# A change to a kernel

A Trainium2 kernel in Tile. Each change is traced through the code before it is run; then its result is given, and at the end why.

## The inputs

From the reference program:

~~~python
kernel_name = 'mk_flamingo_gated_d1_seqx_r2_4d1db9'
~~~

The reference program's inputs, by name, type and shape:

~~~text
x: float32 [8, 512, 512]
ctx_1024: float32 [8, 512, 512]
g_xattn: float32 [1]
g_ffn: float32 [1]
L0_xattn_Wq: float32 [512, 512]
L0_xattn_bq: float32 [512]
L0_xattn_Wk: float32 [512, 512]
L0_xattn_bk: float32 [512]
L0_xattn_Wv: float32 [512, 512]
L0_xattn_bv: float32 [512]
L0_xattn_Wo: float32 [512, 512]
L0_xattn_bo: float32 [512]
L0_ffn_Wr: float32 [512, 8]
L0_ffn_br: float32 [8]
L0_ffn_W1: float32 [8, 512, 2048]
L0_ffn_b1: float32 [8, 2048]
L0_ffn_W2: float32 [8, 2048, 512]
L0_ffn_b2: float32 [8, 512]
~~~

## The kernel

This version passes the check below. Lines that stand in the diff are not repeated here, as marked.

~~~python
from contextlib import ExitStack
# ... lines 2 to 10 stand in the diff
AX = mybir.AxisListType
PSUM = bass.MemoryType.PSUM
DRAM = bass.MemoryType.DRAM
P = 128
B, S, D = 8, 512, 512
NH, HD = 16, 32
QH = P // HD
DC = D // P
TT = S // P
NT = B * TT
# ... lines 21 to 33 stand in the diff
    const = ctx.enter_context(tc.tile_pool(name="const", bufs=1))
    keep = ctx.enter_context(tc.tile_pool(name="keep", bufs=1))
    dram = ctx.enter_context(tc.tile_pool(name="dram", bufs=1, space=DRAM))
    ident = const.tile([P, P], F32, name="ident")
    make_identity(nc, ident)
    nhalf = const.tile([P, 1], F32, name="nhalf")
    nc.gpsimd.memset(nhalf, -0.5)
    def rows_of(ap, n, name):
# ... lines 42 to 51 stand in the diff
    nc.scalar.activation(tg_f, tg_f, AF.Tanh)
    br_c = const.tile([E, 1], F32, name="br_c")
# ... lines 54 to 59 stand in the diff
        probs = at.enter_context(tc.tile_pool(name="probs", bufs=2))
        small = at.enter_context(tc.tile_pool(name="small", bufs=4))
        ps_s = at.enter_context(tc.tile_pool(name="ps_s", bufs=2, space=PSUM))
        ps_t = at.enter_context(tc.tile_pool(name="ps_t", bufs=2, space=PSUM))
        ps_p = at.enter_context(tc.tile_pool(name="ps_p", bufs=1, space=PSUM))
        ps_o = at.enter_context(tc.tile_pool(name="ps_o", bufs=1, space=PSUM))
        x_in, ctx_t, xn_t, q_t, k_t, v_s, o_t = {}, {}, {}, {}, {}, {}, {}
        w = {}
        def load_w(n):
            w[n] = wts.tile([P, DC, D], F32, name=f"w{n}")
            nc.sync.dma_start(out=w[n], in_=a[f"W{n}_t"].rearrange("(c p) o -> p c o", p=P))
        def load_ctx(b):
            ctx_t[b] = acts.tile([P, DC, S], F32, tag="ctx_t", name=f"ctx_t{b}")
            nc.sync.dma_start(out=ctx_t[b], in_=a["ctx_t"][b].rearrange("(c p) s -> p c s", p=P))
        def load_x(b, j, use):
            t = acts.tile([P, D], F32, tag=f"x_{use}", name=f"x_{use}", bufs=4)
            nc.sync.dma_start(out=t, in_=a["x"][b, j * P : (j + 1) * P, :])
            x_in[use, b, j] = t
        def load_bias(n):
            t = wts.tile([P, DC], F32, name=f"b{n}")
            nc.sync.dma_start(out=t, in_=a[f"b{n}_t"])
            return t
        stat = {}
        def norm_stats(key, src):
            mv = small.tile([P, 2], F32, name="mv")
            st = small.tile([P, 6], F32, name="bnst")
            nc.vector.bn_stats(st, src)
            nc.vector.bn_aggr(mv, st)
            rstd = small.tile([P, 1], F32, name="rstd")
            nc.vector.tensor_scalar(rstd, mv[:, 1:2], EPS, None, ALU.add)
            nc.gpsimd.tensor_tensor(rstd, rstd, nhalf, ALU.pow)
            stat[key] = (src, mv, rstd)
        def norm_apply(key):
            src, mv, rstd = stat.pop(key)
            xn = probs.tile([P, D], F32, tag="xn", name="xn", bufs=3)
            nc.vector.tensor_scalar(xn, src, mv[:, 0:1], rstd, ALU.subtract, ALU.mult)
            return xn
        def turned(src):
            pt = ps_t.tile([P, DC, P], F32, tag="pt", name="pt")
            for c in range(DC):
                nc.tensor.transpose(pt[:, c, :], src[:, c * P : (c + 1) * P], ident)
            return pt
        rows_n = {}
        def ln1_stats(b, j):
            norm_stats((1, b, j), x_in.pop((1, b, j)))
        def ln1_apply(b, j):
            rows_n[1, b, j] = norm_apply((1, b, j))
        def ln1_turn(b, j):
            if j == 0:
                xn_t[b] = acts.tile([P, DC, S], F32, tag="xn_t", name=f"xn_t{b}")
            pt = turned(rows_n.pop((1, b, j)))
            nc.scalar.copy(xn_t[b][:, :, j * P : (j + 1) * P], pt)
        def ln2_stats(b, j):
            norm_stats((2, b, j), x_in[2, b, j])
# ... lines 114 to 121 stand in the diff
            pt = turned(rows_n.pop((2, b, j)))
            nc.scalar.copy(xt, pt)
            rows_n[3, b, j] = xt
        def route(b, j):
            t = b * TT + j
            xt = rows_n.pop((3, b, j))
            pl = ps_t.tile([P, P], F32, tag="pt", name="pl")
            for c in range(DC):
                nc.tensor.matmul(pl[:E, :], lhsT=wr[:, c, :], rhs=xt[:, c, :], start=(c == 0), stop=(c == DC - 1))
            lt = small.tile([E, P], F32, name="lt")
            nc.scalar.activation(lt, pl[:E, :], AF.Identity, bias=br_c)
            rows_n[4, b, j] = lt
# ... lines 134 to 142 stand in the diff
        def cols(i):
            return slice(i * P, (i + 1) * P)
        def proj_q(b, c):
            ps = group(lambda ic: w["q"][:, ic, cols(c)], lambda ic: xn_t[b][:, ic, :])
            q_t[b, c] = acts.tile([P, S], F32, tag="q_t", name="q_t")
            nc.scalar.activation(q_t[b, c], ps, AF.Identity, bias=bq[:, c : c + 1], scale=SCALE)
        def proj_k(b, c):
            ps = group(lambda ic: w["k"][:, ic, cols(c)], lambda ic: ctx_t[b][:, ic, :])
            k_t[b, c] = acts.tile([P, S], F32, tag="k_t", name="k_t")
            nc.scalar.activation(k_t[b, c], ps, AF.Identity, bias=bk[:, c : c + 1])
        def proj_v(b, j):
            if j == 0:
# ... lines 155 to 164 stand in the diff
            b, c, qc = u
            if qc == 0:
                sums[b, c] = small.tile([P, TT, QH], F32, name="sums", bufs=2)
            ps = [ps_s.tile([P, 2, S], F32, tag="s", name="s") for _ in range(2)]
            for i in range(QH):
                r = slice(i * HD, (i + 1) * HD)
                nc.tensor.matmul(
                    ps[i // 2][:, i % 2, :],
                    lhsT=q_t[b, c][r, cols(qc)],
                    rhs=k_t[b, c][r, :],
                    start=True,
                    stop=True,
                )
            nm = small.tile([P, QH], F32, name="nm")
            for i in range(2):
                nc.vector.tensor_reduce(nm[:, 2 * i : 2 * i + 2], ps[i], AX.X, ALU.max, negate=True)
            return ps, nm
        def soften(u, ps, nm):
            b, c, qc = u
            pr = probs.tile([P, QH, S], F32, tag="pr", name="pr")
            for i in range(QH):
                nc.scalar.activation(
                    pr[:, i, :],
                    ps[i // 2][:, i % 2, :],
                    AF.Exp,
                    bias=nm[:, i : i + 1],
                    accum_out=sums[b, c][:, qc, i : i + 1],
                )
            p_sb[u] = pr
        def turn_heads(u, heads, evict):
            b, c, qc = u
            if qc == 0 and heads[0] == 0:
                p_t[b, c] = [
                    probs.tile([P, TT, S], F32, tag=f"p_t{i}", name=f"p_t{i}", bufs=1) for i in range(QH)
                ]
            for i in heads:
                pt = turned(p_sb[u][:, i, :])
                evict(p_t[b, c][i][:, :, cols(qc)], pt)
        def weighted(b, c):
            if c == 0:
                o_t[b] = acts.tile([P, DC, S], F32, tag="o_t", name=f"o_t{b}")
            rc = small.tile([P, TT, QH], F32, name="rc", bufs=2)
            nc.vector.reciprocal(rc, sums.pop((b, c)))
            wide = small.tile([P, TT, QH, HD], F32, name="wide", bufs=1)
            nc.gpsimd.tensor_copy(wide, rc.unsqueeze(3).to_broadcast([P, TT, QH, HD]))
            po = ps_o.tile([P, S], F32, tag="po", name="po")
            pts = p_t.pop((b, c))
            for kc in range(TT):
                for i in range(QH):
                    h = QH * c + i
                    nc.tensor.matmul(
                        po[i * HD : (i + 1) * HD, :],
                        lhsT=v_s[b][:, kc, h * HD : (h + 1) * HD],
                        rhs=pts[i][:, kc, :],
                        start=(kc == 0),
                        stop=(kc == TT - 1),
                    )
            pt = ps_t.tile([P, TT, P], F32, tag="pt", name="pt_r")
            for qc in range(TT):
                nc.tensor.transpose(pt[:, qc, :], wide[:, qc, :, :].rearrange("p h d -> p (h d)"), ident)
            over = probs.tile([P, S], F32, tag="over", name="over", bufs=1)
            nc.scalar.copy(over, pt.rearrange("p c q -> p (c q)"))
            nc.vector.tensor_tensor(o_t[b][:, c, :], po, over, ALU.mult)
        def on_act(dst, src):
# ... lines 229 to 257 stand in the diff
            if qc == 0:
                if b + 1 < B and c == 0:
                    for j in range(2, TT):
                        load_x(b + 1, j, 1)
# ... lines 262 to 269 stand in the diff
            load_w("q")
            load_ctx(0)
            load_w("k")
            bq = load_bias("q")
            nc.vector.tensor_scalar(bq, bq, SCALE, None, ALU.mult)
            bk = load_bias("k")
            load_w("v")
            bv_b = wts.tile([P, D], F32, name="bv_b")
            nc.sync.dma_start(out=bv_b, in_=a["bv"].partition_broadcast(P))
            load_w("o")
            bo_b = wts.tile([P, D], F32, name="bo_b")
            nc.sync.dma_start(out=bo_b, in_=a["bo"].partition_broadcast(P))
            nc.vector.tensor_scalar(bo_b, bo_b, tg_x, None, ALU.mult)
            for j in range(TT):
                ln1_stats(0, j)
                ln1_apply(0, j)
                ln1_turn(0, j)
            load_ctx(1)
            for j in range(2):
                load_x(1, j, 1)
            proj_q(0, 0)
            proj_k(0, 0)
            units = [(b, c, qc) for b in range(B) for c in range(DC) for qc in range(TT)]
            soften(units[0], *scores(units[0]))
            for j in range(TT):
                proj_v(0, j)
# ... lines 296 to 302 stand in the diff
                if qc:
# ... lines 304 to 495 stand in the diff
                in_=xn_rows[:, :],
                in_offset=bass.IndirectOffsetOnAxis(ap=slots[:m, e, s : s + 1], axis=0),
# ... lines 498 to 526 stand in the diff
    for e in range(E):
        b2 = ex.tile([P, D], F32, tag="b2", name="b2")
        nc.sync.dma_start(out=b2, in_=a["b2"][e].partition_broadcast(P))
        acc = [ps_a.tile([P, D], F32, tag=f"acc{s}", name=f"acc{s}") for s in range(NST)]
        w1 = w2 = None
        pending = None
        def down(hc, h, w2):
            for s, m in enumerate(ROWS):
                nc.tensor.matmul(
                    acc[s][:m, :],
                    lhsT=h[:, s * P : s * P + m],
                    rhs=w2[:, hc % HG, :],
                    start=(hc == 0),
                    stop=(hc == HC - 1),
                )
        for hc in range(HC):
            if hc % HG == 0:
                g0 = hc * P
                w1 = wp.tile([P, DC, HG * P], F32, tag="w1", name="w1")
                nc.sync.dma_start(
                    out=w1, in_=a["W1"][e, :, g0 : g0 + HG * P].rearrange("(c p) h -> p c h", p=P)
                )
                w2 = wp.tile([P, HG, D], F32, tag="w2", name="w2")
# ... lines 550 to 559 stand in the diff
                        lhsT=w1[:, c, (hc % HG) * P : (hc % HG + 1) * P],
                        rhs=xg_t[e][:, c, cols],
                        start=(c == 0),
                        stop=(c == DC - 1),
                    )
                nc.scalar.activation(h[:, cols], ph, AF.Silu, bias=b1[:, e * HC + hc : e * HC + hc + 1])
            if pending is not None:
                down(*pending)
            pending = (hc, h, w2)
            if hc == HC // 2 and e + 1 < E:
                turn(e + 1)
                if e + 2 < E:
                    gather(e + 2)
        down(*pending)
# ... lines 574 to 595 stand in the diff
    from concourse.bass_utils import run_bass_kernel_spmd as run
    g = {k.removeprefix("L0_xattn_").removeprefix("L0_ffn_"): np.asarray(v) for k, v in inputs.items()}
    arrays = {
        "x": g["x"],
        "ctx_t": g["ctx_1024"].transpose(0, 2, 1),
        "g_xattn": g["g_xattn"],
        "g_ffn": g["g_ffn"],
        **{f"W{n}_t": g[f"W{n}"].T for n in "qkvo"},
        "bq_t": g["bq"].reshape(DC, P).T,
        "bk_t": g["bk"].reshape(DC, P).T,
        "bv": g["bv"],
        "bo": g["bo"],
        "Wr": g["Wr"],
        "br": g["br"],
        "W1": g["W1"],
        "b1_t": g["b1"].reshape(E * HC, P).T,
        "W2": g["W2"],
        "b2": g["b2"],
    }
    arrays = {f"in_{k}": np.ascontiguousarray(v) for k, v in arrays.items()}
    nc = bacc.Bacc("TRN2", target_bir_lowering=False, num_devices=1)
    aps = {
# ... lines 618 to 625 stand in the diff
~~~

## The check

Each version is built for the chip and then run in the instruction-level simulator with its race detector on. The run must end, and the outputs must be finite and agree with the reference within bounds. A version can fail by a data race, a semaphore race, a deadlock, NaN or inf, wrong values, a read of memory that it has not written, or a refusal by the build. The simulator fills memory that was never written with NaN and refuses most reads of bytes that still belong to an earlier tile. Tile gives a tile its slot at its first write; tiles of one tag take their slots in the order in which the code first writes them, while other ready work may be reordered; a deadlock over slots is found when the kernel is built.

## Change 1, to the kernel above

~~~diff
--- before.py
+++ after.py
@@ -2,9 +2,10 @@
 import concourse.bass as bass
 import concourse.tile as tile
 from concourse import mybir
-from concourse.masks import make_identity, make_upper_triangular
+from concourse.masks import make_identity
 from concourse._compat import with_exitstack
 F32 = mybir.dt.float32
+BF16 = mybir.dt.bfloat16
 I32 = mybir.dt.int32
 AF = mybir.ActivationFunctionType
 ALU = mybir.AluOpType
@@ -21,13 +22,14 @@
 E, HID = 8, 2048
 HC = HID // P
 CAP = 615
-CAPP = 624
-HALF = CAPP // 2
-ROWS = [P, P, P, P, CAPP - 4 * P]
+HALVES = [slice(0, 308), slice(308, CAP)]
+ROWS = [P, P, P, P, CAP - 4 * P]
 NST = len(ROWS)
 EPS = 1e-5
 SCALE = 1.0 / float(HD) ** 0.5
 TOP_BIT = 29
+TG = NT // 2
+NONE = 1024
 @with_exitstack
 def gated_block(ctx: ExitStack, tc: tile.TileContext, a: dict, out: bass.AP):
     nc = tc.nc
@@ -42,10 +44,10 @@
         t = const.tile([P, n], F32, name=name)
         nc.sync.dma_start(out=t, in_=ap.partition_broadcast(P))
         return t
-    logits = keep.tile([P, E, NT], F32, name="logits")
-    xn_rows = dram.tile([B * S, D], F32, name="xn_rows")
-    x1_rows = dram.tile([B * S, D], F32, name="x1_rows")
-    eo_rows = dram.tile([E * CAPP, D], F32, name="eo_rows")
+    logits = keep.tile([P, NT, E], F32, name="logits")
+    probs_e = keep.tile([P, NT, E], F32, name="probs_e")
+    gate = keep.tile([P, NT, E], F32, name="gate")
+    xn_rows = dram.tile([B * S + P, D + E], F32, name="xn_rows")
     tg_x = rows_of(a["g_xattn"], 1, "tg_x")
     nc.scalar.activation(tg_x, tg_x, AF.Tanh)
     tg_f = rows_of(a["g_ffn"], 1, "tg_f")
@@ -54,6 +56,78 @@
     nc.sync.dma_start(out=br_c, in_=a["br"].rearrange("(e o) -> e o", o=1))
     wr = const.tile([P, DC, E], F32, name="wr")
     nc.sync.dma_start(out=wr, in_=a["Wr"].rearrange("(c p) e -> p c e", p=P))
+    def iota(name, shape, pattern, base=0, per_row=0, dt=F32):
+        t = const.tile(shape, dt, name=name)
+        nc.gpsimd.iota(
+            t, pattern, base=base, channel_multiplier=per_row, allow_small_or_imprecise_dtypes=True
+        )
+        return t
+    e_m8 = iota("e_m8", [P, E], [[1, E]], base=-E)
+    e_m16 = iota("e_m16", [P, E], [[1, E]], base=-2 * E)
+    lane = iota("lane", [P, P], [[1, P]])
+    row_no = iota("row_no", [P, 1], [[0, 1]], per_row=1)
+    tile_no = iota("tile_no", [P, NST], [[1, NST]])
+    tok_tile = iota("tok_tile", [P, 2, TG], [[1, 2], [2, TG]])
+    spare = iota("spare", [P, 1], [[0, 1]], base=B * S, per_row=1)
+    spare_m = iota("spare_m", [P, 1], [[0, 1]], base=-B * S, per_row=-1)
+    at_r = iota("at_r", [P, P], [[0, P]], per_row=1, dt=I32)
+    at_c = iota("at_c", [P, P], [[1, P]], dt=I32)
+    same = const.tile([P, P], BF16, name="same")
+    before = const.tile([P, P], BF16, name="before")
+    nc.vector.tensor_tensor(before, at_r, at_c, ALU.is_lt)
+    for t in (at_r, at_c):
+        nc.vector.tensor_scalar(t, t, 4, None, ALU.logical_shift_right)
+    nc.vector.tensor_tensor(same, at_r, at_c, ALU.is_equal)
+    nc.vector.tensor_tensor(before, before, same, ALU.mult)
+    ones = const.tile([P, 2 * P], F32, name="ones")
+    nc.gpsimd.memset(ones, 1.0)
+    none = const.tile([P, D + E], F32, name="none")
+    nc.gpsimd.memset(none, 0.0)
+    nc.sync.dma_start(out=xn_rows[B * S :, :], in_=none)
+    nc.sync.dma_start(out=out[B * S :, :], in_=none[:, :D])
+    def choose_soft(pool, t0, t1):
+        n = t1 - t0
+        mx = pool.tile([P, n], F32, tag="mx", name="mx")
+        nc.vector.tensor_reduce(mx, logits[:, t0:t1, :], AX.X, ALU.max)
+        pr = probs_e[:, t0:t1, :]
+        nc.vector.tensor_tensor(
+            pr, logits[:, t0:t1, :], mx.unsqueeze(2).to_broadcast([P, n, E]), ALU.subtract
+        )
+        nc.scalar.activation(pr, pr, AF.Exp)
+    def choose(pool, t0, t1):
+        n = t1 - t0
+        shape = [P, n, E]
+        pr = probs_e[:, t0:t1, :]
+        sm = pool.tile([P, n], F32, tag="sm", name="sm")
+        nc.vector.tensor_reduce(sm, pr, AX.X, ALU.add)
+        nc.vector.reciprocal(sm, sm)
+        nc.vector.tensor_tensor(pr, pr, sm.unsqueeze(2).to_broadcast(shape), ALU.mult)
+        def largest(p, k):
+            m = pool.tile([P, n], F32, tag="m", name="m")
+            nc.vector.tensor_reduce(m, p, AX.X, ALU.max)
+            oh = pool.tile(shape, F32, tag=f"oh{k}", name=f"oh{k}")
+            nc.vector.tensor_tensor(oh, p, m.unsqueeze(2).to_broadcast(shape), ALU.is_equal)
+            nc.vector.scalar_tensor_tensor(
+                oh, oh, -float(E), e_m8.unsqueeze(1).to_broadcast(shape), ALU.mult, ALU.add
+            )
+            nc.vector.tensor_reduce(m, oh, AX.X, ALU.min)
+            nc.vector.tensor_tensor(
+                oh, e_m16.unsqueeze(1).to_broadcast(shape), m.unsqueeze(2).to_broadcast(shape), ALU.is_equal
+            )
+            return oh
+        oh0 = largest(pr, 0)
+        rest = pool.tile(shape, F32, tag="rest", name="rest")
+        nc.vector.scalar_tensor_tensor(rest, oh0, -2.0, pr, ALU.mult, ALU.add)
+        oh1 = largest(rest, 1)
+        g = gate[:, t0:t1, :]
+        nc.vector.tensor_tensor(oh0, oh0, oh1, ALU.add)
+        nc.vector.tensor_tensor(g, pr, oh0, ALU.mult)
+        nc.vector.scalar_tensor_tensor(g, oh0, -1.0, g, ALU.add, ALU.add)
+        weight = pool.tile(shape, F32, tag="weight", name="weight")
+        nc.gpsimd.tensor_scalar(weight, pr, tg_f, None, ALU.mult)
+        nc.sync.dma_start(
+            out=xn_rows[t0 * P : t1 * P, D:].rearrange("(j p) e -> p j e", p=P), in_=weight
+        )
     with ExitStack() as at:
         wts = at.enter_context(tc.tile_pool(name="wts", bufs=1))
         acts = at.enter_context(tc.tile_pool(name="acts", bufs=2))
@@ -114,8 +188,8 @@
         def ln2_apply(b, j):
             t = b * TT + j
             xn = norm_apply((2, b, j))
-            nc.sync.dma_start(out=x1_rows[t * P : (t + 1) * P, :], in_=x_in.pop((2, b, j)))
-            nc.sync.dma_start(out=xn_rows[t * P : (t + 1) * P, :], in_=xn)
+            nc.sync.dma_start(out=out[t * P : (t + 1) * P, :], in_=x_in.pop((2, b, j)))
+            nc.sync.dma_start(out=xn_rows[t * P : (t + 1) * P, :D], in_=xn)
             rows_n[2, b, j] = xn
         def ln2_turn(b, j):
             xt = probs.tile([P, DC, P], F32, tag="xn2_t", name="xn2_t")
@@ -134,9 +208,10 @@
         def route_turn(b, j):
             pl = ps_t.tile([P, E], F32, tag="pt", name="pl_t")
             nc.tensor.transpose(pl, rows_n.pop((4, b, j)), ident[:E, :E])
-            nc.vector.tensor_copy(logits[:, :, b * TT + j], pl)
-        def group(lhs, rhs):
-            ps = ps_p.tile([P, S], F32, tag="pj", name="pj")
+            nc.vector.tensor_copy(logits[:, b * TT + j, :], pl)
+        def group(lhs, rhs, ps=None):
+            if ps is None:
+                ps = ps_p.tile([P, S], F32, tag="pj", name="pj")
             for ic in range(DC):
                 nc.tensor.matmul(ps, lhsT=lhs(ic), rhs=rhs(ic), start=(ic == 0), stop=(ic == DC - 1))
             return ps
@@ -155,10 +230,12 @@
                 v_s[b] = acts.tile([P, TT, D], F32, tag="v_s", name=f"v_s{b}")
             ps = group(lambda ic: ctx_t[b][:, ic, cols(j)], lambda ic: w["v"][:, ic, :])
             nc.vector.tensor_tensor(v_s[b][:, j, :], ps, bv_b, ALU.add)
-        def proj_o(b, j):
+        def add_bo(b, j):
             x = x_in[2, b, j]
             nc.gpsimd.tensor_tensor(x, x, bo_b, ALU.add)
-            ps = group(lambda ic: o_t[b][:, ic, cols(j)], lambda ic: w["o"][:, ic, :])
+        def proj_o(b, j, ps=None):
+            x = x_in[2, b, j]
+            ps = group(lambda ic: o_t[b][:, ic, cols(j)], lambda ic: w["o"][:, ic, :], ps)
             nc.vector.scalar_tensor_tensor(x, ps, tg_x, x, ALU.mult, ALU.add)
         p_sb, p_t, sums, recips = {}, {}, {}, {}
         def scores(u):
@@ -229,29 +306,32 @@
             nc.scalar.copy(dst, src)
         def on_dve(dst, src):
             nc.vector.tensor_copy(dst, src)
-        def tasks(b, c, qc):
-            nb, nc_ = (b, c + 1) if c + 1 < DC else (b + 1, 0)
-            main, more = [], []
-            if qc == 0 and nb < B:
-                main.append((proj_q, nb, nc_))
-            if qc == 1 and nb < B:
-                main.append((proj_k, nb, nc_))
-            if qc == 2 and b + 1 < B:
-                main.append((proj_v, b + 1, c))
-            if qc == 3 and b > 0:
-                main.append((proj_o, b - 1, c))
+        NQ = B * DC
+        main, more = {}, {}
+        def put(table, q, qc, f, *args):
+            table.setdefault((q + qc // TT, qc % TT), []).append((f, *args))
+        def put_ln2(q, qc, b, j):
+            put(more, q - 1, qc, add_bo, b, j)
+            put(main, q, qc, proj_o, b, j)
+            for i, f in enumerate((ln2_stats, ln2_apply, ln2_turn, route, route_turn)):
+                put(more, q, qc + 1 + i, f, b, j)
+            if j == TT - 1:
+                put(more, q, qc + 7, choose_soft, small, b * TT, (b + 1) * TT)
+                put(more, q, qc + 9, choose, small, b * TT, (b + 1) * TT)
+        for q in range(NQ):
+            b, c = divmod(q, DC)
+            if q + 1 < NQ:
+                put(main, q, 0, proj_q, *divmod(q + 1, DC))
+                put(main, q, 1, proj_k, *divmod(q + 1, DC))
             if b + 1 < B:
-                for j in {0: (0,), 1: (1,), 2: (2, 3), 3: ()}[c]:
-                    step = (ln1_stats, ln1_apply, ln1_turn)
-                    if qc < 3:
-                        more.append((step[qc], b + 1, j))
-            pb, pc = (b, c - 1) if c else (b - 1, DC - 1)
-            if pb > 0:
-                more.append(((ln2_stats, ln2_apply, ln2_turn, route)[qc], pb - 1, pc))
-            ppb, ppc = (pb, pc - 1) if pc else (pb - 1, DC - 1)
-            if ppb > 0 and qc == 0:
-                more.append((route_turn, ppb - 1, ppc))
-            return main, more
+                put(main, q, 2, proj_v, b + 1, c)
+                for j in ((0,), (1,), (2, 3), ())[c]:
+                    for i, f in enumerate((ln1_stats, ln1_apply, ln1_turn)):
+                        put(more, q, i, f, b + 1, j)
+                if b:
+                    put_ln2(q, 3, b - 1, c)
+        for j in range(TT):
+            put_ln2(NQ - DC + j // 2, 2 + j % 2, B - 2, j)
         def loads(b, c, qc):
             if qc == 2 and c == 2 and b + 2 < B:
                 load_ctx(b + 2)
@@ -262,8 +342,15 @@
                 if b + 2 < B and c == 3:
                     for j in range(2):
                         load_x(b + 2, j, 1)
-                if b > 0:
-                    load_x(b - 1, c, 2)
+                if c == DC - 1:
+                    load_x(b, 0, 2)
+                    if b == B - 2:
+                        load_x(b, 1, 2)
+                elif b == B - 1 and c == 0:
+                    load_x(b - 1, 2, 2)
+                    load_x(b - 1, 3, 2)
+                elif 0 < b < B - 1:
+                    load_x(b - 1, c + 1, 2)
         with tc.manual_schedule():
             for j in range(TT):
                 load_x(0, j, 1)
@@ -296,7 +383,6 @@
             for n, u in enumerate(units):
                 b, c, qc = u
                 loads(b, c, qc)
-                main, more = tasks(b, c, qc)
                 nxt = units[n + 1] if n + 1 < len(units) else None
                 if nxt:
                     ps, nm = scores(nxt)
@@ -304,192 +390,155 @@
                     turn_heads(u, (0, 1), on_act)
                 if nxt:
                     soften(nxt, ps, nm)
-                for f, *args in main:
+                for f, *args in main.pop((n // TT, qc), ()):
                     f(*args)
                 if qc == 0:
                     if n:
                         weighted(*units[n - 1][:2])
                     turn_heads(u, (0, 1), on_act)
-                for f, *args in more:
+                for f, *args in more.pop((n // TT, qc), ()):
                     f(*args)
                 turn_heads(u, (2, 3), on_dve)
                 p_sb.pop(u)
-            weighted(B - 1, DC - 1)
-            ln2_stats(B - 2, DC - 1)
-            ln2_apply(B - 2, DC - 1)
-            ln2_turn(B - 2, DC - 1)
-            route_turn(B - 2, DC - 2)
-            route(B - 2, DC - 1)
+            last = B - 1
+            for j in range(1, TT):
+                load_x(last, j, 2)
             for j in range(TT):
-                load_x(B - 1, j, 2)
-            for j in range(TT + 2):
+                add_bo(last, j)
+            weighted(last, DC - 1)
+            for key in sorted(more):
+                for f, *args in more.pop(key):
+                    f(*args)
+            ps = [ps_s.tile([P, 2, S], F32, tag="s", name="s_o") for _ in range(2)]
+            for j in range(TT + 4):
                 if j < TT:
-                    proj_o(B - 1, j)
-                    ln2_stats(B - 1, j)
-                if 1 <= j <= TT:
-                    ln2_apply(B - 1, j - 1)
-                    ln2_turn(B - 1, j - 1)
-                if j == 1:
-                    route_turn(B - 2, DC - 1)
-                if j > 1:
-                    route(B - 1, j - 2)
-            for j in range(TT):
-                route_turn(B - 1, j)
+                    proj_o(last, j, ps[j // 2][:, j % 2, :])
+                    ln2_stats(last, j)
+                    if j:
+                        ln2_apply(last, j - 1)
+                        ln2_turn(last, j - 1)
+                elif j == TT:
+                    ln2_apply(last, TT - 1)
+                    ln2_turn(last, TT - 1)
+                if 2 <= j < TT + 2:
+                    route(last, j - 2)
+                if 3 <= j < TT + 3:
+                    route_turn(last, j - 3)
+            choose_soft(small, NT - TT, NT)
+            choose(small, NT - TT, NT)
     rt = ctx.enter_context(tc.tile_pool(name="rt", bufs=1))
     wp = ctx.enter_context(tc.tile_pool(name="wp", bufs=3))
     hot = ctx.enter_context(tc.tile_pool(name="hot", bufs=2))
     ex = ctx.enter_context(tc.tile_pool(name="ex", bufs=2))
     ps_h = ctx.enter_context(tc.tile_pool(name="ps_h", bufs=3, space=PSUM))
     ps_a = ctx.enter_context(tc.tile_pool(name="ps_a", bufs=1, space=PSUM))
-    full = [P, E, NT]
-    def over_e(t):
-        return t.unsqueeze(1).to_broadcast(full)
-    def over_t(t):
-        return t.unsqueeze(2).to_broadcast(full)
-    def by_token(t):
-        return t.rearrange("p e t -> p t e")
-    def flat(t):
-        return t.rearrange("p e t -> p (e t)")
-    def rtile(name, shape=None, dt=F32):
-        return rt.tile(full if shape is None else shape, dt, name=name)
+    def rtile(name, shape, dt=F32):
+        return rt.tile(shape, dt, name=name)
     tt, stt, ts = nc.vector.tensor_tensor, nc.vector.scalar_tensor_tensor, nc.vector.tensor_scalar
-    ones = rtile("ones", [P, P])
-    nc.gpsimd.memset(ones, 1.0)
-    before = rtile("before", [P, P])
-    make_upper_triangular(nc, before, val=1.0, diag=False)
-    e_m8 = rtile("e_m8")
-    nc.gpsimd.iota(
-        e_m8, [[1, E], [0, NT]], base=-E, channel_multiplier=0, allow_small_or_imprecise_dtypes=True
-    )
-    e_row = rtile("e_row")
-    nc.gpsimd.iota(
-        e_row, [[CAPP, E], [0, NT]], base=0, channel_multiplier=0, allow_small_or_imprecise_dtypes=True
-    )
-    tok = rtile("tok", [P, NT])
-    nc.gpsimd.iota(tok, [[P, NT]], base=0, channel_multiplier=1, allow_small_or_imprecise_dtypes=True)
-    lane = rtile("lane", [P, P])
-    nc.gpsimd.iota(lane, [[1, P]], base=0, channel_multiplier=0, allow_small_or_imprecise_dtypes=True)
-    tile_no = rtile("tile_no", [P, NST])
-    nc.gpsimd.iota(tile_no, [[1, NST]], base=1, channel_multiplier=0, allow_small_or_imprecise_dtypes=True)
-    carry = rtile("carry")
-    nc.gpsimd.memset(carry, 1.0)
-    nc.gpsimd.memset(carry[:, :, 0:1], 0.0)
-    bits = rtile("bits", [P, TOP_BIT + 1], I32)
-    for i in range(TOP_BIT + 1):
-        nc.gpsimd.memset(bits[:, i : i + 1], 1 << i)
     b1 = rtile("b1", [P, E * HC])
     nc.sync.dma_start(out=b1, in_=a["b1_t"])
-    mx = rtile("mx", [P, NT])
-    nc.vector.tensor_reduce(mx, by_token(logits), AX.X, ALU.max)
-    pr = rtile("pr_r")
-    tt(pr, logits, over_e(mx), ALU.subtract)
-    nc.scalar.activation(pr, pr, AF.Exp)
-    sm = rtile("sm", [P, NT])
-    nc.vector.tensor_reduce(sm, by_token(pr), AX.X, ALU.add)
-    nc.vector.reciprocal(sm, sm)
-    tt(pr, pr, over_e(sm), ALU.mult)
-    def largest(p, k):
-        m = rtile(f"m{k}", [P, NT])
-        nc.vector.tensor_reduce(m, by_token(p), AX.X, ALU.max)
-        oh = rtile(f"oh{k}")
-        tt(oh, p, over_e(m), ALU.is_equal)
-        stt(flat(oh), flat(oh), -float(E), flat(e_m8), ALU.mult, ALU.add)
-        first = rtile(f"first{k}", [P, NT])
-        nc.vector.tensor_reduce(first, by_token(oh), AX.X, ALU.min)
-        ts(first, first, float(E), None, ALU.add)
-        tt(oh, e_m8, over_e(first), ALU.is_equal)
-        return m, oh
-    m0, oh0 = largest(pr, 0)
-    rest = rtile("rest")
-    stt(flat(rest), flat(oh0), -2.0, flat(pr), ALU.mult, ALU.add)
-    m1, oh1 = largest(rest, 1)
-    gate = rtile("gate")
-    chosen = rtile("chosen")
-    tt(chosen, oh0, oh1, ALU.add)
-    tt(gate, pr, chosen, ALU.mult)
-    stt(flat(gate), flat(chosen), -1.0, flat(gate), ALU.add, ALU.add)
-    hits = rtile("hits")
-    def total(mask, name):
-        part = rt.tile([P, E], F32, tag="part", name="part")
-        nc.vector.tensor_reduce(part, mask, AX.X, ALU.add)
-        ps = ps_h.tile([P, E], F32, tag="ph", name=name)
-        nc.tensor.matmul(ps, lhsT=ones, rhs=part, start=True, stop=True)
-        return ps
-    thr = rtile("thr", [P, E], I32)
+    by_exp = rtile("by_exp", [P, 2 * P])
+    ps_g = ps_h.tile([P, 2, P], F32, tag="ph", name="ps_g")
+    for i in range(2):
+        g = rtile(f"gate{i}", [P, E, TG])
+        nc.vector.tensor_copy(g, gate.rearrange("p (u i) e -> p i e u", i=2)[:, i])
+        nc.tensor.transpose(ps_g[:, i, :], g.rearrange("p e u -> p (e u)"), ident)
+    nc.vector.tensor_copy(by_exp, ps_g.rearrange("p i l -> p (i l)"))
+    mask = rtile("mask", [P, 2 * P], BF16)
+    thr = rtile("thr", [P, 1], I32)
     nc.vector.memset(thr, 0)
-    cand = rtile("cand", [P, E], I32)
-    inc = rtile("inc", [P, E], I32)
+    cand = rtile("cand", [P, 1], I32)
+    nc.vector.memset(cand, 1 << TOP_BIT)
+    inc = rtile("inc", [P, 1], I32)
     for i in range(TOP_BIT, -1, -1):
-        tt(cand, thr, bits[:, i : i + 1].to_broadcast([P, E]), ALU.bitwise_or)
-        tt(hits, gate, over_t(cand.bitcast(F32)), ALU.is_ge)
-        cnt = total(hits, "cnt")
-        ts(inc, cnt, float(CAP), float(1 << i), ALU.is_ge, ALU.mult)
+        cnt = hot.tile([P, 1], BF16, tag="cnt", name="cnt")
+        with nc.allow_low_precision(reason="whole numbers up to 256"):
+            ts(mask, by_exp, cand.bitcast(F32), None, ALU.is_ge, ALU.add, accum_out=cnt)
+        ps = ps_h.tile([P, 1], F32, tag="ph", name="cnt_ps")
+        nc.tensor.matmul(ps, lhsT=same, rhs=cnt, start=True, stop=True)
+        ts(inc, ps, float(CAP), float(1 << i), ALU.is_ge, ALU.mult)
+        if i:
+            stt(cand, inc, 1 << (i - 1), thr, ALU.bitwise_or, ALU.bitwise_or)
         tt(thr, thr, inc, ALU.bitwise_or)
-    def places(mask, dst):
-        ps = ps_h.tile([P, 2, E * NT], F32, tag="ph", name="places")
-        nc.tensor.matmul(ps[:, 0, :], lhsT=before, rhs=flat(mask), start=True, stop=True)
-        nc.tensor.matmul(ps[:, 1, :], lhsT=ones, rhs=flat(mask), start=True, stop=True)
-        tot = rt.tile([P, E * NT], F32, tag="tot", name="tot")
-        nc.vector.tensor_copy(tot, ps[:, 1, :])
-        run = rt.tile([P, E * NT], F32, tag="run", name="run")
-        nc.vector.tensor_tensor_scan(run, flat(carry), tot, 0.0, ALU.mult, ALU.add)
-        tt(run, run, tot, ALU.subtract)
-        tt(flat(dst), ps[:, 0, :], run, ALU.add)
-    sel = rtile("sel")
-    ties = rtile("ties")
-    pos = rtile("pos")
-    need = rtile("need", [P, E])
-    tt(sel, gate, over_t(thr.bitcast(F32)), ALU.is_gt)
-    tt(ties, gate, over_t(thr.bitcast(F32)), ALU.is_equal)
-    above = total(sel, "above")
-    ts(need, above, -1.0, float(CAP), ALU.mult, ALU.add)
-    places(ties, pos)
-    tt(hits, pos, over_t(need), ALU.is_lt)
-    tt(ties, ties, hits, ALU.mult)
-    tt(sel, sel, ties, ALU.add)
-    places(sel, pos)
-    pos_i = rtile("pos_i", dt=I32)
-    nc.vector.tensor_copy(pos_i, pos)
-    lo_i = rtile("lo_i", dt=I32)
-    ts(lo_i, pos_i, P - 1, None, ALU.bitwise_and)
-    ts(pos_i, pos_i, 7, None, ALU.logical_shift_right)
-    lo = rtile("lo")
-    nc.vector.tensor_copy(lo, lo_i)
-    hi = rtile("hi")
-    nc.vector.tensor_copy(hi, pos_i)
-    stt(flat(hi), flat(hi), 1.0, flat(sel), ALU.add, ALU.mult)
+    above, ties = rtile("above", [P, 2 * P]), rtile("ties", [P, 2 * P])
+    tot = rtile("tot", [P, 2], BF16)
+    with nc.allow_low_precision(reason="whole numbers up to 256"):
+        ts(above, by_exp, thr.bitcast(F32), None, ALU.is_gt, ALU.add, accum_out=tot[:, 0:1])
+        ts(ties, by_exp, thr.bitcast(F32), None, ALU.is_equal, ALU.add, accum_out=tot[:, 1:2])
+    ps = ps_h.tile([P, 2], F32, tag="ph", name="off_ps")
+    nc.tensor.matmul(ps, lhsT=before, rhs=tot, start=True, stop=True)
+    ps_n = ps_h.tile([P, 1], F32, tag="ph", name="n_ps")
+    nc.tensor.matmul(ps_n, lhsT=same, rhs=tot[:, 0:1], start=True, stop=True)
+    run_a, run_t = rtile("run_a", [P, 2 * P]), rtile("run_t", [P, 2 * P])
+    nc.vector.tensor_tensor_scan(run_a, ones, above, 0.0, ALU.mult, ALU.add)
+    nc.vector.tensor_tensor_scan(run_t, ones, ties, 0.0, ALU.mult, ALU.add)
+    off = rtile("off", [P, 2])
+    ts(off, ps, -1.0 - NONE, None, ALU.add)
+    tt(off[:, 1:2], off[:, 1:2], ps_n, ALU.add)
+    stt(run_a, run_a, off[:, 0:1], above, ALU.add, ALU.mult)
+    ts(run_t, run_t, off[:, 1:2], None, ALU.add)
+    stt(ties, run_t, float(CAP - NONE), ties, ALU.is_lt, ALU.mult)
+    tt(run_t, run_t, ties, ALU.mult)
+    stt(run_a, run_a, float(NONE), run_t, ALU.add, ALU.add)
+    ps_b = ps_h.tile([P, 2, P], F32, tag="ph", name="ps_b")
+    for i in range(2):
+        nc.tensor.transpose(ps_b[:, i, :], run_a[:, i * P : (i + 1) * P], ident)
+    pos = rtile("pos", [P, 2, E, TG], I32)
+    flat_p = pos.rearrange("p i e u -> p (i e u)")
+    nc.vector.tensor_copy(flat_p, ps_b.rearrange("p i l -> p (i l)"))
+    lo, hi = rtile("lo", [P, 2, E, TG], I32), rtile("hi", [P, 2, E, TG], I32)
+    ts(lo.rearrange("p i e u -> p (i e u)"), flat_p, P - 1, None, ALU.bitwise_and)
+    ts(hi.rearrange("p i e u -> p (i e u)"), flat_p, 7, None, ALU.logical_shift_right)
     slots = rtile("slots", [P, E, NST], I32)
     def slot_tokens(e):
-        by_tile = hot.tile([P, NT, NST], F32, tag="by_tile", name="by_tile")
-        tt(
-            by_tile,
-            hi[:, e, :].unsqueeze(2).to_broadcast([P, NT, NST]),
-            tile_no.unsqueeze(1).to_broadcast([P, NT, NST]),
-            ALU.is_equal,
+        bt = hot.tile([P, 3, 2, TG, NST], BF16, tag="by_tile", name="by_tile")
+        shape = [P, TG, NST]
+        for i in range(2):
+            tt(
+                bt[:, 0, i],
+                hi[:, i, e, :].unsqueeze(2).to_broadcast(shape),
+                tile_no.unsqueeze(1).to_broadcast(shape),
+                ALU.is_equal,
+            )
+            tt(bt[:, 1, i], bt[:, 0, i], tok_tile[:, i, :].unsqueeze(2).to_broadcast(shape), ALU.mult)
+        ts(
+            bt[:, 2].rearrange("p i u s -> p (i u s)"),
+            bt[:, 0].rearrange("p i u s -> p (i u s)"),
+            row_no,
+            None,
+            ALU.mult,
         )
-        tt(by_tile, by_tile, tok.unsqueeze(2).to_broadcast([P, NT, NST]), ALU.mult)
-        ps = ps_h.tile([P, NST], F32, tag="ph", name="slot_ps")
-        step = NT // 4
+        ps = ps_h.tile([P, 3, NST], F32, tag="ph", name="slot_ps")
+        step = TG // 2
         for g in range(4):
-            by_lane = hot.tile([P, step, P], F32, tag="by_lane", name="by_lane")
+            i, u0 = g // 2, g % 2 * step
+            by_lane = hot.tile([P, step, P], BF16, tag="by_lane", name="by_lane")
             tt(
                 by_lane,
-                lo[:, e, g * step : (g + 1) * step].unsqueeze(2).to_broadcast([P, step, P]),
+                lo[:, i, e, u0 : u0 + step].unsqueeze(2).to_broadcast([P, step, P]),
                 lane.unsqueeze(1).to_broadcast([P, step, P]),
                 ALU.is_equal,
             )
             for j in range(step):
-                t = g * step + j
                 nc.tensor.matmul(
-                    ps, lhsT=by_lane[:, j, :], rhs=by_tile[:, t, :], start=(t == 0), stop=(t == NT - 1)
+                    ps,
+                    lhsT=by_lane[:, j, :],
+                    rhs=bt[:, :, i, u0 + j, :],
+                    start=(g == 0 and j == 0),
+                    stop=(g == 3 and j == step - 1),
                 )
-        nc.vector.tensor_copy(slots[:, e, :], ps)
-    xg, xg_t = {}, {}
+        at = hot.tile([P, 3, NST], F32, tag="at", name="at")
+        nc.vector.tensor_copy(at, ps)
+        tok = hot.tile([P, NST], F32, tag="tok", name="tok")
+        stt(tok, at[:, 1, :], float(P), at[:, 2, :], ALU.mult, ALU.add)
+        stt(tok, at[:, 0, :], spare_m, tok, ALU.mult, ALU.add)
+        ts(slots[:, e, :], tok, spare, None, ALU.add)
+    xg, xg_t, gates = {}, {}, {}
     def gather(e):
         slot_tokens(e)
         xg[e] = []
         for s, m in enumerate(ROWS):
-            t = ex.tile([P, D], F32, tag="xg", name="xg", bufs=NST)
+            t = ex.tile([P, D + E], F32, tag="xg", name="xg", bufs=NST)
             nc.gpsimd.indirect_dma_start(
                 out=t[:m, :],
                 out_offset=None,
@@ -498,29 +547,15 @@
             )
             xg[e].append(t)
     def turn(e):
-        xg_t[e] = ex.tile([P, DC, CAPP], F32, tag="xg_t", name="xg_t")
+        xg_t[e] = ex.tile([P, DC, CAP], F32, tag="xg_t", name="xg_t")
+        gates[e] = ex.tile([P, NST], F32, tag="gates", name="gates")
         for s, (t, m) in enumerate(zip(xg.pop(e), ROWS)):
             pt = ps_h.tile([P, DC, P], F32, tag="ph", name="pt_x")
             for c in range(DC):
                 nc.tensor.transpose(pt[:, c, :m], t[:m, c * P : (c + 1) * P], ident[:m, :m])
             nc.vector.tensor_copy(xg_t[e][:, :, s * P : s * P + m], pt[:, :, :m])
+            nc.gpsimd.tensor_copy(gates[e][:m, s : s + 1], t[:m, D + e : D + e + 1])
     gather(0)
-    pick = rtile("pick")
-    rows, gs = [], []
-    ts(pick, pos, float(CAP - 1), None, ALU.min)
-    tt(pick, pick, e_row, ALU.add)
-    for k, (oh, m) in enumerate(((oh0, m0), (oh1, m1))):
-        tt(hits, oh, pick, ALU.mult)
-        r = rtile(f"row{k}", [P, NT], I32)
-        with nc.allow_low_precision(reason="whole numbers"):
-            nc.vector.tensor_reduce(r, by_token(hits), AX.X, ALU.add)
-        tt(hits, oh, sel, ALU.mult)
-        g = rtile(f"gs{k}", [P, NT])
-        nc.vector.tensor_reduce(g, by_token(hits), AX.X, ALU.add)
-        tt(g, g, m, ALU.mult)
-        ts(g, g, tg_f, None, ALU.mult)
-        rows.append(r)
-        gs.append(g)
     turn(0)
     gather(1)
     HG = 4
@@ -550,10 +585,9 @@
                 nc.sync.dma_start(
                     out=w2, in_=a["W2"][e, g0 : g0 + HG * P, :].rearrange("(c p) d -> p c d", p=P)
                 )
-            h = ex.tile([P, CAPP], F32, tag="h", name="h", bufs=3)
-            for half in range(2):
-                cols = slice(half * HALF, (half + 1) * HALF)
-                ph = ps_h.tile([P, HALF], F32, tag="ph", name="ph")
+            h = ex.tile([P, CAP], F32, tag="h", name="h", bufs=3)
+            for cols in HALVES:
+                ph = ps_h.tile([P, cols.stop - cols.start], F32, tag="ph", name="ph")
                 for c in range(DC):
                     nc.tensor.matmul(
                         ph,
@@ -574,22 +608,14 @@
         for s, m in enumerate(ROWS):
             eo = ex.tile([P, D], F32, tag="eo", name="eo", bufs=4)
             tt(eo[:m, :], acc[s][:m, :], b2[:m, :], ALU.add)
-            r0 = e * CAPP + s * P
-            nc.sync.dma_start(out=eo_rows[r0 : r0 + m, :], in_=eo[:m, :])
-    out_r = out.rearrange("b (j p) d -> (b j) p d", p=P)
-    for t in range(NT):
-        acc_x = ex.tile([P, D], F32, tag="x1", name="x1", bufs=4)
-        nc.sync.dma_start(out=acc_x, in_=x1_rows[t * P : (t + 1) * P, :])
-        for k in range(2):
-            y = ex.tile([P, D], F32, tag="xg", name="y", bufs=NST)
+            nc.scalar.activation(eo[:m, :], eo[:m, :], AF.Copy, scale=gates[e][:m, s : s + 1])
             nc.gpsimd.indirect_dma_start(
-                out=y,
-                out_offset=None,
-                in_=eo_rows[:, :],
-                in_offset=bass.IndirectOffsetOnAxis(ap=rows[k][:, t : t + 1], axis=0),
+                out=out[:, :],
+                out_offset=bass.IndirectOffsetOnAxis(ap=slots[:m, e, s : s + 1], axis=0),
+                in_=eo[:m, :],
+                in_offset=None,
+                compute_op=ALU.add,
             )
-            stt(acc_x, y, gs[k][:, t : t + 1], acc_x, ALU.mult, ALU.add)
-        nc.sync.dma_start(out=out_r[t], in_=acc_x)
 def kernel(**inputs):
     import numpy as np
     import concourse.bacc as bacc
@@ -618,8 +644,8 @@
         k.removeprefix("in_"): nc.dram_tensor(k, v.shape, mybir.dt.from_np(v.dtype), kind="ExternalInput").ap()
         for k, v in arrays.items()
     }
-    out = nc.dram_tensor("out_x", (B, S, D), F32, kind="ExternalOutput").ap()
+    out = nc.dram_tensor("out_x", (B * S + P, D), F32, kind="ExternalOutput").ap()
     with tile.TileContext(nc) as tc:
         gated_block(tc, aps, out)
     r = run(nc, [arrays], core_ids=[0])
-    return r.results[0]["out_x"]
+    return r.results[0]["out_x"][: B * S].reshape(B, S, D)
~~~

### Trace

1. The hunks in diff order.
   - Imports: `BF16` is added. `CAPP`/`HALF` become `HALVES` and `ROWS` (last entry 103). `TG=16`, `NONE=1024`.
   - `logits` becomes `[P,NT,E]`. `probs_e` and `gate` are new in `keep`. `xn_rows` becomes `[4224,520]`. `x1_rows` and `eo_rows` go.
   - Iotas, `same`, `before`, `ones` and `none` are new in `const`. `choose_soft` and `choose` use pool `small`.
   - `ln2_apply` stores x rows to `out` and xn rows to `xn_rows[:, :D]`.
   - `group` takes an optional `ps`. `proj_o` is split into `add_bo` and `proj_o`.
   - `tasks` becomes the tables `main`/`more`. `loads` places the `x_2` loads anew. The tail uses tag "s" for `proj_o`.
   - Routing works on `by_exp`, with one (expert, tile pair) per partition. Slots are found by bf16 matmuls.
   - `turn` also fills `gates`. The output is scattered with `compute_op=ALU.add` onto `out`.

2. SBUF in the first phase, in bytes: `wts` about 36,900; `acts` 90,112 (four 8 KiB tags twice, `q_t`/`k_t` 8,192, x tags 16,384); `probs` 61,440; `small` about 7,300; `const` about 6,200; `keep` 3,072. The sum is about 205,100 against roughly 212,990 usable (the Trainium skill's SBUF page gives about 208 KiB). It fits, with more than 5 KiB left. In PSUM, `ps_h` 3 + `ps_a` 5 = 8 banks.

3. Does `choose` find the same experts? `oh = eq*-8 + (e-8)`, whose minimum is e-16 at the first match, and it is compared with `e_m16 = e-16`. Correct. `gate = pr*c + (c-1)` gives -1 where not chosen. `scalar_tensor_tensor` now takes `[P,4,8]` patterns where the earlier code flattened. The Trainium skill does not name a dimension limit for that instruction, so this stays a small doubt.

4. Is the counting exact? Partition (e,u) holds tiles 2u and 2u+1, which is 256 tokens. `cnt` in bf16 reaches 256 at most, which is exact. `same` groups partitions by >>4, 16 rows per expert. `before` is taken from the unshifted rows and then masked. `cand = inc | bit | thr` is computed before `thr` is updated, so both use the old `thr`. At i=0 no new `cand` is needed.

5. Positions: `off0 = before-1025`. A selected token's `run_a` becomes position-1024, and adding 1024 restores it. Ties add `ps_n` and are limited to below CAP-1024. An unselected token gives 1024, so hi=8 matches no `tile_no` 0..4. In `slot_tokens`, tile numbers up to 31 and rows up to 127 are exact in bf16. An empty slot becomes row 4096+p, so indices within one scatter stay unique, as the DMA page demands of accumulate-add.

6. Are `out` stores ordered before the scatters, and scatters with each other? All touch the one tensor `out`, which the dependency hook would have to follow. How it handles an external DRAM tensor is not printed. This remains a possible race, not a shown one.

7. The new task tables. For q=4b+c with 1<=b<=6, `put_ln2(q, 3, b-1, c)` gives `add_bo` at (q-1,3), `proj_o` at (q,3), stats at (q+1,0), apply at (q+1,1). First trip: b=1,c=0, q=4. `add_bo(0,0)` is at (3,3), and `load_x(0,0,2)` is at (3,0) under `c == DC - 1`. Loaded before use. Middle trip: `add_bo(2,2)` at (13,3); b=3,c=1 loads (2,2) at (13,0). Good. Last: (6,0) and (6,1) load at (27,0) and are used at (27,2) and (27,3); (6,2) and (6,3) load at (28,0) and are used at (28,2) and (28,3). Every tile is loaded before its use.

8. Do the `x_2` slots suffice? `load_x` has `bufs=4` for tag `x_2`. A tile is released only after `nc.sync.dma_start(out=out[...], in_=x_in.pop((2, b, j)))` in `ln2_apply`. In steady state a tile loaded at (L,0) is stored at (L+2,1), so at a load the tiles of L-2, L-1 and L are live: three.
   Around q=27:
   - (25,0) loads (5,2), stored at (27,1).
   - (26,0) loads (5,3). `put_ln2(27, 3, 5, 3)` puts `proj_o` at (27,3), stats at (28,0), apply at (28,1).
   - (27,0) loads (6,0) and (6,1). Live: (5,2), (5,3), (6,0), (6,1): four. The slot of (5,1), stored at (26,1), is free by then.
   - (28,0) loads (6,2), into the slot of (5,2). Live: (5,3), (6,0), (6,1), (6,2).
   - (28,0) next loads (6,3), a fifth. The only tile that can go first is (5,3).

9. Can (5,3) be released before that load? Its statistics run in `more` of (28,0) and its store at (28,1), both after `loads(b, c, qc)` of (28,0), all inside `tc.manual_schedule()`. The load of (6,3) and the store of (5,3) are both issued on `nc.sync`. The load stands first and waits for a slot that the later store must free. An in-order queue never reaches that store. (6,0) is no help: `put_ln2(28, 2, 6, 0)` stores it at (29,0). This closes as a cycle if the manual order is kept, which the name says and no printed line contradicts.

10. Could the count be off by one because a batch-5 row finishes earlier? `put` maps qc+1+i with qc=3: i=0 gives 4, so (28,0); i=1 gives 5, so (28,1). `load_x` sits under `if qc == 0`, and `elif b == B - 1 and c == 0` is q=28. The count stands. The removed `tasks` with one load per c kept about two tiles live.

11. The tail: (6,2) is stored at (30,0) and (6,3) at (30,1). (7,0) loads at (31,0), then three more load after the loop: four live, which fits. `ps_s` tiles "s" are free after the last `soften`. `choose` for batch 6 falls at (32,0) and is drained by `sorted(more)`. `gates` with two buffers: `turn(e+1)` replaces e-1, whose scatters came earlier.

12. Weighing: the routing arithmetic closes. The accumulate onto `out` and the 3-D `scalar_tensor_tensor` are only possible faults. The fifth `x_2` tile in a ring of four, with its release later on the same queue, is met at build. The forecast is a slot deadlock; the remaining doubt is whether the builder lets the later store pass the blocked load.

Verdict before the run: it deadlocks (chance of passing: 27 in 100).

### Result

The version deadlocked.

~~~text
DeadlockException: Deadlock detected!
Tile x_2_7551 (needed by I-7552, InstDMACopy from kernel.py::150) is waiting for a slot of tag 'x_2' (without tag= or offset=, a tile's tag is its name) of pool 'acts' (bufs=4); all of that tag's slots are held by x_2_7004, x_2_7303, x_2_7305, x_2_7549.
If the tiles on a line above must be live at the same time, raise bufs= for their tag or give some of them another tag.
  line 648, in kernel: with tile.TileContext(nc) as tc:
~~~

## Trying a fix

Steps 8 and 9 found it: `x_2_7551` is the (6,3) tile, and the four holders, `x_2_7004` to `x_2_7549`, are (5,3), (6,0), (6,1), (6,2). The repair must load (6,3) after the (28,1) store and before `add_bo` at (28,3), without a fifth buffer.

~~~diff
--- before.py
+++ after.py
@@ -334,4 +334,6 @@
             put_ln2(NQ - DC + j // 2, 2 + j % 2, B - 2, j)
         def loads(b, c, qc):
+            if qc == 2 and b == B - 1 and c == 0:
+                load_x(b - 1, 3, 2)
             if qc == 2 and c == 2 and b + 2 < B:
                 load_ctx(b + 2)
@@ -349,5 +351,4 @@
                 elif b == B - 1 and c == 0:
                     load_x(b - 1, 2, 2)
-                    load_x(b - 1, 3, 2)
                 elif 0 < b < B - 1:
                     load_x(b - 1, c + 1, 2)
~~~

At (28,2) the store of (5,3) is already issued, so the load of (6,3) takes its slot and four tiles stay live. `add_bo` reads the tile at (28,3), one unit later. The next load, (7,0) at (31,0), comes after all batch-6 stores. No space is added. The remaining risk lies in what was traced but never simulated: the integer immediates of the threshold search and the accumulating scatters onto `out`. Chance of passing: 77 in 100.

The patched version passed the check.

The run confirms that loading (6,3) at (28,2) breaks the slot cycle; the patched version was not run on a chip. It cures the fault in four buffers and gives up two units of the prefetch distance of that one tile, which `add_bo` still reads a unit later. The other place to mend is `bufs=4` in `load_x`: a fifth buffer for `x_2` costs 2,048 bytes per partition, which step 2's total leaves room for.

## Why change 1 failed

The deciding rule is the message's: a tile waits while all slots of its tag are held. Under `tc.manual_schedule()` a load that waits for a store written after it on the same engine can never get its slot.

Before the change the same `bufs=4` was protected by `load_x(b - 1, c, 2)`: one load per c, each tile stored one c later, and the last batch loaded only after the final `ln2_apply` of batch `B - 2`.

On a chip. The build stops while the instructions are being ordered, so no program exists and nothing reaches a chip.

The trace in hindsight. The forecast was right. Steps 8 and 9 decided it, with step 10 confirming the store of (5,3) at (28,1). Step 9 rested on a condition, that "the manual order is kept", and both the deadlock and the pass after one moved load are consistent with it. The doubts left open in steps 3 and 6, the 3-D `scalar_tensor_tensor` and the ordering of accesses to `out`, stand unchanged in the patched version, which the build and the simulator's race detector accepted. That settles them for the check only.

To carry over. When a change moves prefetch loads earlier, batches them, or moves a tile's last reader later under a fixed program order, tabulate for each tile of the tag its load slot and the slot of its last reader, and count the live tiles at the irregular last batches, where two loads fall in one step, not only in steady state.
